# A change to a kernel

A Trainium2 kernel in Tile. Each change is traced through the code before it is run; then its result is given, and at the end why.

## The kernel

This version passes the check below.

~~~python
from collections import deque
from contextlib import ExitStack
from functools import partial
from itertools import count
import concourse.bass as bass
import concourse.tile as tile
from concourse import mybir
from concourse.masks import make_identity
from concourse._compat import with_exitstack
F32 = mybir.dt.float32
U16 = mybir.dt.uint16
AF = mybir.ActivationFunctionType
ALU = mybir.AluOpType
AX = mybir.AxisListType
PSUM = bass.MemoryType.PSUM
DRAM = bass.MemoryType.DRAM
@with_exitstack
def tile_conv_knn_mamba(ctx: ExitStack, tc: tile.TileContext, w: dict, out: bass.AP):
    nc = tc.nc
    x = w["x"]
    NB, C, H, W = x.shape
    L = H * W
    WS = 8
    NN = WS * WS
    K = 9
    KO = K - 1
    NQ = H // WS
    NW = W // WS
    NP = NW // 2
    Q = 512
    QH = Q // 2
    QJ = Q // 128
    O = w["L0_conv_ew"].shape[1]
    NS = w["L1_conv_A_log"].shape[2]
    R = w["L1_conv_dt_w"].shape[1]
    D = w["L1_conv_dt_w"].shape[2]
    NL = w["L1_conv_ln_g"].shape[0]
    NT = w["L1_conv_conv_w"].shape[1]
    HALO = NT - 1
    CB = 64
    NB3 = D // CB
    NPR = NS // 2
    EPS = 1e-5
    assert C == 96 and O == 2 * C and D == 2 * C and WS * W == Q and D == 128 + CB and NN == CB
    const = ctx.enter_context(tc.tile_pool(name="const", bufs=1))
    dram1 = ctx.enter_context(tc.tile_pool(name="dram1", bufs=1, space=DRAM))
    dram = ctx.enter_context(tc.tile_pool(name="dram", bufs=3, space=DRAM))
    ident = const.tile([128, 128], F32, name="ident")
    make_identity(nc, ident)
    cmat = const.tile([C, C], F32, name="cmat")
    nc.vector.tensor_scalar(cmat, ident[:C, :C], -1.0 / C, None, ALU.add)
    node = const.tile([NN, 1], F32, name="node")
    nc.gpsimd.iota(node, pattern=[[0, 1]], base=0, channel_multiplier=1, allow_small_or_imprecise_dtypes=True)
    minus_node = const.tile([NN, 1], F32, name="minus_node")
    nc.vector.tensor_scalar(minus_node, node, -1.0, None, ALU.mult)
    neg1 = const.tile([128, 1], F32, name="neg1")
    nc.vector.memset(neg1, -1.0)
    eps_t = const.tile([128, 1], F32, name="eps_t")
    nc.vector.memset(eps_t, EPS)
    NOH = 2
    ohs = []
    for i in range(NOH):
        oh = const.tile([128, 2, NN, KO], F32, name=f"oh{i}")
        for j in range(2):
            nc.vector.tensor_copy(
                oh[NN:128, j], ident[NN:128, NN:128].unsqueeze(2).to_broadcast([NN, NN, KO])
            )
        ohs.append(oh)
    NHS = 2
    own = const.tile([NN + 1, NN], F32, name="own")
    nc.vector.memset(own, -0.5)
    nc.vector.tensor_copy(own[:NN], ident[:NN, :NN])
    hss = []
    for i in range(NHS):
        hs = const.tile([NN + 1, NW, NN], F32, name=f"hs{i}")
        nc.vector.tensor_scalar(hs[:NN], ident[:NN, :NN].unsqueeze(1).to_broadcast([NN, NW, NN]), -1e30, None, ALU.mult)
        hss.append(hs)
    def load(name, shape, src):
        t = const.tile(shape, F32, name=name)
        nc.sync.dma_start(out=t, in_=src)
        return t
    def column(name, key, n=1):
        src = w[key].rearrange("(n p o) -> p n o", n=n, o=1)
        return load(name, [C, n, 1], src)
    def compact(name, src):
        t = const.tile([128, 2], F32, name=name)
        src = src.rearrange("(p o) -> p o", o=1)
        nc.scalar.dma_start(out=t[:, 0:1], in_=src[:128])
        for h in range(2):
            nc.scalar.dma_start(out=t[h * CB : (h + 1) * CB, 1:2], in_=src[128:])
        return t
    def rows(name, src, n):
        t = const.tile([128, 3, n], F32, name=name)
        nc.vector.memset(t, 0.0)
        nc.scalar.dma_start(out=t[:, 0, :], in_=src[:128])
        for h in range(2):
            nc.scalar.dma_start(out=t[h * CB : (h + 1) * CB, 1 + h, :], in_=src[128:])
        return t
    fc1T = load("fc1T", [C, C], w["L0_conv_fc1_w"])
    fc1_b, fc1_s, fc1_t = (column(f"fc1_{k}", f"L0_conv_fc1_{k}") for k in "bst")
    ewT = load("ewT", [C, 2, O], w["L0_conv_ew"].rearrange("(j p) o -> p j o", p=C))
    e_b, e_s, e_t = (compact(f"e{k}", w[f"L0_conv_e{k}"]) for k in "bst")
    fc2T = rows("fc2T", w["L0_conv_fc2_w"], C)
    fc2_b, fc2_s, fc2_t = (column(f"fc2_{k}", f"L0_conv_fc2_{k}") for k in "bst")
    with tc.tile_pool(name="scales", bufs=1) as sp:
        srow = sp.tile([128, C], F32, name="fc2_srow")
        nc.sync.dma_start(out=srow, in_=w["L0_conv_fc2_s"].unsqueeze(0).to_broadcast([128, C]))
        nc.vector.tensor_tensor(fc2T, fc2T, srow.unsqueeze(1).to_broadcast([128, 3, C]), ALU.mult)
    for bb, ss, tt in ((fc1_b, fc1_s, fc1_t), (e_b, e_s, e_t), (fc2_b, fc2_s, fc2_t)):
        nc.vector.tensor_tensor(bb, bb, ss, ALU.mult)
        nc.vector.tensor_tensor(bb, bb, tt, ALU.add)
    ewd = const.tile([C, O], F32, name="ewd")
    nc.vector.tensor_tensor(ewd, ewT[:, 0, :], ewT[:, 1, :], ALU.subtract)
    ew1 = ewT[:, 0, :]
    ew2 = ewT[:, 1, :]
    dup = ident.rearrange("p (h c) -> p h c", h=2)
    fold = const.tile([128, CB], F32, name="fold")
    nc.vector.tensor_tensor(fold, dup[:, 0], dup[:, 1], ALU.add)
    bsel = const.tile([128, NPR, 128], F32, name="bsel")
    nc.vector.tensor_copy(
        bsel.rearrange("k p (h c) -> k (p h) c", h=2),
        ident[:, R : R + NS].unsqueeze(2).to_broadcast([128, NS, CB]),
    )
    ones_cc = const.tile([C, C], F32, name="ones_cc")
    nc.vector.memset(ones_cc, 1.0)
    mhalf = const.tile([128, QJ], F32, name="mhalf")
    nc.vector.memset(mhalf, -0.5)
    NDA = 4
    das = [const.tile([128, NB3, Q], F32, name=f"da{i}") for i in range(NDA)]
    zeros = const.tile([128, NB3], F32, name="zeros")
    nc.vector.memset(zeros, 0.0)
    NHN = 2
    hns = []
    for i in range(NHN):
        t = const.tile([128, HALO + Q], F32, name=f"hn{i}")
        nc.vector.memset(t, 1.0)
        hns.append(t)
    dbls = []
    for i in range(2):
        t = const.tile([128, Q], F32, name=f"dbl{i}")
        nc.vector.memset(t, 1.0)
        dbls.append(t)
    conv_in, z_in, conv_b, xproj, dt_w, a_neg, dp_diag, out_w = ([] for _ in range(8))
    with tc.tile_pool(name="setup", bufs=2) as sp, tc.tile_pool(name="setup_ps", bufs=2, space=PSUM) as spp:
        for i in range(NL):
            iw = sp.tile([C, 2 * D], F32, tag="iw", name=f"in_w{i}")
            nc.scalar.dma_start(out=iw, in_=w["L1_conv_in_w"][i])
            g = sp.tile([C, 1], F32, tag="g", name=f"g{i}")
            nc.scalar.dma_start(out=g, in_=w["L1_conv_ln_g"][i].rearrange("(p o) -> p o", o=1))
            lb = sp.tile([C, C + 1], F32, tag="lb", name=f"lb{i}")
            nc.vector.memset(lb, 0.0)
            nc.scalar.dma_start(out=lb[:, C : C + 1], in_=w["L1_conv_ln_b"][i].rearrange("(p o) -> p o", o=1))
            gw = sp.tile([C, 2 * D], F32, tag="gw", name=f"gw{i}")
            nc.vector.tensor_scalar(gw, iw, g, None, ALU.mult)
            cm = sp.tile([C, C + 1], F32, tag="cm", name=f"cm{i}")
            nc.vector.memset(cm, 0.0)
            nc.vector.tensor_copy(cm[:, :C], cmat)
            pb = spp.tile([C + 1, 2 * D], F32, tag="pb", name=f"pb{i}")
            nc.tensor.matmul(pb, lhsT=cm, rhs=gw, start=True, stop=False)
            nc.tensor.matmul(pb, lhsT=lb, rhs=iw, start=False, stop=True)
            wz = const.tile([128, D], F32, name=f"z_in{i}")
            nc.vector.memset(wz, 0.0)
            nc.vector.tensor_copy(wz[: C + 1], pb[:, D:])
            z_in.append(wz)
            cw = sp.tile([C + 1, NT, D], F32, tag="cw", name=f"cw{i}")
            nc.scalar.dma_start(
                out=cw.rearrange("p k d -> p (k d)"),
                in_=w["L1_conv_conv_w"][i].rearrange("k d -> (k d)").unsqueeze(0).to_broadcast([C + 1, NT * D]),
            )
            wc = const.tile([128, NT, D], F32, name=f"conv_in{i}")
            nc.vector.memset(wc, 0.0)
            nc.vector.tensor_tensor(wc[: C + 1], cw, pb[:, :D].unsqueeze(1).to_broadcast([C + 1, NT, D]), ALU.mult)
            conv_in.append(wc)
            conv_b.append(compact(f"conv_b{i}", w["L1_conv_conv_b"][i]))
            xproj.append(rows(f"xproj{i}", w["L1_conv_xproj_w"][i], R + 2 * NS))
            out_w.append(rows(f"out_w{i}", w["L1_conv_out_w"][i], C))
            dw = const.tile([128, D], F32, name=f"dt_w{i}")
            nc.vector.memset(dw, 0.0)
            nc.scalar.dma_start(out=dw[:R], in_=w["L1_conv_dt_w"][i])
            nc.scalar.dma_start(out=dw[R + 2 * NS : R + 2 * NS + 1], in_=w["L1_conv_dt_b"][i].rearrange("(o d) -> o d", o=1))
            dt_w.append(dw)
            an = const.tile([128, NB3, NPR], F32, name=f"a{i}")
            for k in range(NB3):
                for h in range(2):
                    nc.scalar.dma_start(
                        out=an[h * CB : (h + 1) * CB, k, :],
                        in_=w["L1_conv_A_log"][i].rearrange("(k c) (n h) -> h k c n", c=CB, h=2)[h, k],
                    )
            nc.scalar.activation(an, an, AF.Exp)
            nc.vector.tensor_scalar(an, an, -1.0, None, ALU.mult)
            a_neg.append(an)
            dp = compact(f"dp{i}", w["L1_conv_Dp"][i])
            dd = const.tile([128, 2, 128], F32, name=f"dp_diag{i}")
            for j in range(2):
                nc.vector.tensor_scalar(dd[:, j, :], ident, dp[:, j : j + 1], None, ALU.mult)
            dp_diag.append(dd)
    gpT = load("gpT", [C, C], w["L1_conv_gp_w"])
    gp_b = column("gp_b", "L1_conv_gp_b")
    fusT = load("fusT", [C, 2, C], w["L1_conv_fus_w"].rearrange("(j p) o -> p j o", p=C))
    fus_b = column("fus_b", "L1_conv_fus_b")
    bn_g = column("bn_g", "L1_conv_bn_g")
    bn_b = column("bn_b", "L1_conv_bn_b")
    stats = const.tile([C, NB * NQ, nc.vector.BN_STATS_DIM], F32, name="stats")
    x1_d = [dram1.tile([C, L], F32, name=f"x1_d{b}") for b in range(NB)]
    o_d = [dram1.tile([C, L], F32, name=f"o_d{b}") for b in range(NB)]
    main = ExitStack()
    pr = main.enter_context(tc.tile_pool(name="ring", bufs=2))
    pb = main.enter_context(tc.tile_pool(name="ps_b", bufs=1, space=PSUM))
    pd = main.enter_context(tc.tile_pool(name="ps_d", bufs=1, space=PSUM))
    py = main.enter_context(tc.tile_pool(name="ps_y", bufs=1, space=PSUM))
    pm = main.enter_context(tc.tile_pool(name="ps_m", bufs=2, space=PSUM))
    seqs = {}
    between = deque()
    later = [[], []]
    late = []
    turn = count()
    unset = set(range(NDA))
    TABLE = object()
    means = {}
    gcs = {}
    NSEQ = 13
    def half(h):
        return slice(h * CB, (h + 1) * CB)
    closing, opening = [], []
    def apart(products, use):
        closing.append((products, use))
    def close_steps():
        while closing:
            products, use = closing.pop(0)
            opening.append(partial(use, products()))
    def open_steps():
        while opening:
            opening.pop(0)()
    nodes_of = {}
    chosen_of = {}
    def nearest(b, q):
        nm = f"{b}_{q}"
        xr = pr.tile([C, Q], F32, tag="seq", name=f"x_{nm}", bufs=NSEQ)
        seqs[b, q] = xr
        nc.sync.dma_start(out=xr, in_=x[b].rearrange("c h w -> c (h w)")[:, bass.ts(q, Q)])
        yield
        yield
        pf = pm.tile([C, Q], F32, tag="mm", name=f"pf_{nm}")
        nc.tensor.matmul(pf, lhsT=fc1T, rhs=xr, start=True, stop=True)
        y = pr.tile([C, Q], F32, tag="y0", name=f"y_{nm}")
        nodes_of[b, q] = y
        nc.scalar.activation(
            y.rearrange("p (w r c) -> p r w c", w=NW, r=WS),
            pf.rearrange("p (r w c) -> p r w c", r=WS, w=NW),
            AF.Identity,
            bias=fc1_b[:, 0, :],
            scale=fc1_s[:, 0, :],
        )
        yield
        sq = pr.tile([C, Q], F32, tag="sq", name=f"sq_{nm}")
        nc.gpsimd.tensor_tensor(sq, y, y, ALU.mult)
        yield
        ss = pm.tile([C, Q], F32, tag="mm", name=f"ss_{nm}")
        nc.tensor.matmul(ss, lhsT=ones_cc, rhs=sq, start=True, stop=True)
        nc.scalar.copy(sq[0:1], ss[0:1])
        ss_d = dram.tile([1, Q], F32, tag="ss_d", name=f"ssd_{nm}")
        nc.sync.dma_start(out=ss_d, in_=sq[0:1])
        r4 = pr.tile([128, 2, QJ], F32, tag="r4", name=f"r4_{nm}")
        nc.sync.dma_start(out=r4[:, 1], in_=ss_d.rearrange("o (p j) -> (o p) j", j=QJ))
        yield
        yield
        nc.gpsimd.tensor_scalar(r4[:, 0], r4[:, 1], 1e-24, None, ALU.max)
        nc.gpsimd.tensor_tensor(r4[:, 0], r4[:, 0], mhalf, ALU.pow)
        nc.gpsimd.tensor_tensor(r4[:, 1], r4[:, 1], r4[:, 0], ALU.mult)
        nc.gpsimd.tensor_tensor(r4[:, 1], r4[:, 1], r4[:, 0], ALU.mult)
        yield
        r4_d = dram.tile([2, Q], F32, tag="r4_d", name=f"r4d_{nm}")
        nc.sync.dma_start(out=r4_d.rearrange("t (p j) -> p t j", j=QJ), in_=r4[:, 0:2])
        rn = pr.tile([C, Q], F32, tag="rs", name=f"rn_{nm}")
        nc.sync.dma_start(out=rn, in_=r4_d[0:1, :].to_broadcast([C, Q]))
        hs = hss[(b * NQ + q) % NHS]
        nc.sync.dma_start(out=hs[NN : NN + 1].rearrange("o w j -> o (w j)"), in_=r4_d[1:2, :])
        yield
        yield
        xn = pr.tile([C, Q], F32, tag="xn", name=f"xn_{nm}", bufs=1)
        nc.gpsimd.tensor_tensor(xn, y, rn, ALU.mult)
        yield
        sc = pm.tile([128, NP, NN], F32, tag="mm", name=f"sc_{nm}")
        hs4 = hs.rearrange("k (p h) j -> k p h j", h=2)
        for h in range(2):
            nc.tensor.matmul(sc[half(h)], lhsT=own, rhs=hs4[:, :, h, :], start=True, stop=False)
            for p in range(NP):
                nodes = xn[:, bass.ts(2 * p + h, NN)]
                nc.tensor.matmul(sc[half(h), p, :], lhsT=nodes, rhs=nodes, start=False, stop=(p == NP - 1))
        scs = pr.tile([128, NP, NN], F32, tag="scs", name=f"scs_{nm}", bufs=1)
        nc.scalar.copy(scs, sc)
        yield
        idx = pr.tile([128, NP, KO], U16, tag="idx", name=f"idx_{nm}")
        for p in range(NP):
            m1 = pr.tile([128, KO], F32, tag="m1", name=f"m1_{nm}_{p}")
            nc.vector.max(m1, scs[:, p, :])
            nc.vector.max_index(idx[:, p, :], m1, scs[:, p, :])
            if p + 1 < NP:
                yield
        idx_d = dram.tile([NP, 128, KO], U16, tag="idx_d", name=f"idxd_{nm}")
        nc.sync.dma_start(out=idx_d.rearrange("p i k -> i p k"), in_=idx)
        chosen_of[b, q] = idx_d
    def edges(b, q):
        nm = f"{b}_{q}"
        y = nodes_of.pop((b, q))
        idx_d = chosen_of.pop((b, q))
        for hf in range(2):
            idb = pr.tile([NN, NP, NN * KO], U16, tag="idb", name=f"idb_{nm}_{hf}", bufs=1)
            nc.sync.dma_start(
                out=idb.rearrange("j w n -> j (w n)"),
                in_=idx_d.rearrange("(s p) i k -> s (p i k)", s=2)[hf : hf + 1].to_broadcast([NN, NP * NN * KO]),
            )
            yield
            for p in (1, 0):
                ohj = ohs[p][0:NN].rearrange("j w i k -> j w (i k)")
                numbers = idb[:, 2 * p : 2 * p + 2, :]
                if p == 0:
                    nc.gpsimd.tensor_scalar(ohj, numbers, node, None, ALU.is_equal)
                else:
                    nc.scalar.activation(ohj, numbers, AF.Abs, bias=minus_node)
                    nc.scalar.activation(ohj, ohj, AF.Relu, bias=1.0, scale=-1.0)
                yield
            vus = []
            for p in range(2):
                pv = pm.tile([128, 2, O], F32, tag="mm", name=f"pv_{nm}_{hf}_{p}")
                for h in range(2):
                    nodes = y[:, bass.ts(4 * hf + 2 * p + h, NN)]
                    nc.tensor.matmul(pv[0:NN, h, :], lhsT=nodes, rhs=ew2, start=True, stop=True)
                    nc.tensor.matmul(pv[NN:128, h, :], lhsT=nodes, rhs=ewd, start=True, stop=True)
                vu = pr.tile([128, 2, O], F32, tag="vu", name=f"vu_{nm}_{hf}_{p}")
                nc.scalar.copy(vu, pv)
                vus.append(vu)
                yield
            if hf == 0:
                hqa = pr.tile([128, Q], F32, tag="hqa", name=f"hqa_{nm}", bufs=1)
                hqb = pr.tile([128, QH], F32, tag="hqb", name=f"hqb_{nm}", bufs=1)
                hqa4 = hqa.rearrange("p (r w c) -> p w r c", r=WS, w=NW)
                hqb4 = hqb.rearrange("p (r w c) -> p w r c", r=WS, w=NP)
            for p in range(2):
                ohw = [ohs[p][:, h].rearrange("j i k -> j (i k)") for h in range(2)]
                at = next(turn) % NDA
                g3 = das[at]
                unset.add(at)
                for part in range(3):
                    t = pm.tile([128, Q], F32, tag="mm", name=f"t_{nm}_{hf}_{p}_{part}")
                    if part < 2:
                        nc.tensor.matmul(t, lhsT=vus[p][:, part, :128], rhs=ohw[part], start=True, stop=True)
                    else:
                        for h in range(2):
                            nc.tensor.matmul(
                                t[half(h)], lhsT=vus[p][:, h, 128:], rhs=ohw[h], start=True, stop=True
                            )
                    g = g3[:, part, :]
                    j = part // 2
                    nc.scalar.activation(g, t, AF.Gelu, bias=e_b[:, j : j + 1], scale=e_s[:, j : j + 1])
                    w2 = 2 * hf + p
                    later[1].append(
                        partial(
                            nc.vector.tensor_reduce,
                            hqb4[:, w2] if part == 2 else hqa4[:, 2 * w2 + part],
                            g.rearrange("p (r c k) -> p r c k", r=WS, k=KO),
                            AX.X,
                            ALU.max,
                        )
                    )
                if p == 0:
                    yield TABLE
            if hf == 1:
                t = pm.tile([128, Q], F32, tag="mm", name=f"ta_{nm}")
                nc.tensor.matmul(t, lhsT=ew1[:, :128], rhs=y, start=True, stop=True)
                sa = pr.tile([128, Q], F32, tag="sa", name=f"sa_{nm}", bufs=1)
                nc.scalar.activation(
                    sa.rearrange("p (r w c) -> p r w c", r=WS, w=NW),
                    t.rearrange("p (w r c) -> p r w c", r=WS, w=NW),
                    AF.Gelu,
                    bias=e_b[:, 0:1],
                    scale=e_s[:, 0:1],
                )
                t = pm.tile([128, QH], F32, tag="mm", name=f"tb_{nm}")
                y4 = y.rearrange("c (p h i) -> c h p i", h=2, i=NN)
                for h in range(2):
                    nc.tensor.matmul(t[half(h)], lhsT=ew1[:, 128:], rhs=y4[:, h], start=True, stop=True)
                sb = pr.tile([128, QH], F32, tag="sb", name=f"sb_{nm}", bufs=1)
                nc.scalar.activation(
                    sb.rearrange("p (r w c) -> p r w c", r=WS, w=NP),
                    t.rearrange("p (w r c) -> p r w c", r=WS, w=NP),
                    AF.Gelu,
                    bias=e_b[:, 1:2],
                    scale=e_s[:, 1:2],
                )
            nc.scalar.preload_act_table_set("natural_log_exp_and_others")
            yield
            yield
        yield
        late.append(partial(nc.vector.tensor_tensor, hqa, hqa, sa, ALU.max))
        late.append(partial(nc.vector.tensor_tensor, hqb, hqb, sb, ALU.max))
        yield
        xr = seqs[b, q]
        def product():
            pf = pm.tile([C, Q], F32, tag="mm", name=f"pf2_{nm}")
            nc.tensor.matmul(pf, lhsT=fc2T[:, 0, :], rhs=hqa, start=True, stop=False)
            pf4 = pf.rearrange("o (r p h c) -> o h r p c", r=WS, h=2, c=WS)
            for h in range(2):
                nc.tensor.matmul(
                    pf4[:, h],
                    lhsT=fc2T[:, 1 + h, :],
                    rhs=hqb.rearrange("k (r p c) -> k r p c", r=WS, c=WS),
                    start=False,
                    stop=(h == 1),
                )
            return pf
        apart(product, lambda pf: nc.vector.scalar_tensor_tensor(xr, pf, fc2_b[:, 0, :], xr, ALU.add, ALU.add))
        yield
        nc.sync.dma_start(out=x1_d[b][:, bass.ts(q, Q)], in_=xr)
        if q == 0:
            means[b] = pr.tile([C, NQ], F32, tag="mean", name=f"mean_{b}")
        nc.vector.reduce_sum(means[b][:, q : q + 1], xr, AX.X)
        yield
    def pooled(b):
        mean = pr.tile([C, 1], F32, tag="mean1", name=f"mean1_{b}")
        nc.vector.reduce_sum(mean, means.pop(b), AX.X)
        yield
        pg = pm.tile([C, 1], F32, tag="mm", name=f"pg_{b}")
        nc.tensor.matmul(pg, lhsT=gpT, rhs=mean, start=True, stop=True)
        yield
        gp = pr.tile([C, 1], F32, tag="gp", name=f"gp_{b}")
        nc.scalar.activation(gp, pg, AF.Relu, bias=gp_b[:, 0, :], scale=1.0 / L)
        yield
        gc = pr.tile([C, 1], F32, tag="gc", name=f"gc_{b}")
        def product():
            ps = pm.tile([C, 1], F32, tag="mm", name=f"pg2_{b}")
            nc.tensor.matmul(ps, lhsT=fusT[:, 1, :], rhs=gp, start=True, stop=True)
            return ps
        apart(product, lambda ps: nc.vector.tensor_tensor(gc, ps, fus_b[:, 0, :], ALU.add))
        yield
        gcs[b] = gc
    items = [(b, i, k) for b in range(NB) for i in range(NL) for k in range(NQ)]
    NI = len(items)
    made = {}
    carried = {}
    def norm(n):
        b, i, k = items[n]
        nm = f"{b}_{i}_{k}"
        seq = seqs[b, k]
        hn = hns[n % NHN]
        if k == 0:
            nc.gpsimd.memset(hn[:, :HALO], 0.0)
        else:
            nc.gpsimd.tensor_copy(hn[:, :HALO], hns[(n - 1) % NHN][:, Q:])
        pc = pm.tile([C, Q], F32, tag="mm", name=f"pc_{nm}")
        nc.tensor.matmul(pc, lhsT=cmat, rhs=seq, start=True, stop=True)
        sq = pr.tile([C, Q], F32, tag="sq", name=f"sqv_{nm}")
        nc.scalar.activation(sq, pc, AF.Square)
        yield
        ps = pm.tile([C, Q], F32, tag="mm", name=f"pvar_{nm}")
        nc.tensor.matmul(ps, lhsT=ones_cc, rhs=sq, start=True, stop=True)
        rs = pr.tile([C, Q], F32, tag="rs", name=f"rs_{nm}")
        nc.scalar.activation(rs, ps, AF.Ln, bias=eps_t[:C], scale=1.0 / C)
        nc.scalar.activation(rs, rs, AF.Exp, scale=-0.5)
        yield
        nc.gpsimd.tensor_tensor(hn[:C, HALO:], seq, rs, ALU.mult)
    def prelude(n):
        b, i, k = items[n]
        nm = f"{b}_{i}_{k}"
        hn = hns[n % NHN]
        xc = pr.tile([128, Q + QH], F32, tag="xc", name=f"xc_{nm}")
        z = pr.tile([128, Q + QH], F32, tag="z", name=f"z_{nm}", bufs=4)
        def project(wt, taps, part, out, bias):
            ps = pm.tile([128, QH if part else Q], F32, tag="mm", name=f"pj{part}_{nm}_{taps}")
            for t in range(taps):
                off = HALO + 1 - taps + t
                if part == 0:
                    nc.tensor.matmul(
                        ps, lhsT=wt[:, t, :128], rhs=hn[:, off : off + Q], start=(t == 0), stop=(t == taps - 1)
                    )
                    continue
                for h in range(2):
                    nc.tensor.matmul(
                        ps[half(h)],
                        lhsT=wt[:, t, 128:],
                        rhs=hn[:, off + h * QH : off + (h + 1) * QH],
                        start=(t == 0),
                        stop=(t == taps - 1),
                    )
            nc.scalar.activation(out[:, Q:] if part else out[:, :Q], ps, AF.Silu, bias=bias)
        project(conv_in[i], NT, 0, xc, conv_b[i][:, 0:1])
        yield TABLE
        project(conv_in[i], NT, 1, xc, conv_b[i][:, 1:2])
        for part in range(2):
            project(z_in[i].unsqueeze(1), 1, part, z, 0.0)
        nc.scalar.preload_act_table_set("natural_log_exp_and_others")
        yield
        dbl = dbls[n % 2]
        ps = pm.tile([R + 2 * NS, Q], F32, tag="mm", name=f"pd_{nm}")
        nc.tensor.matmul(ps, lhsT=xproj[i][:, 0, :], rhs=xc[:, :Q], start=True, stop=False)
        for h in range(2):
            nc.tensor.matmul(
                ps[:, bass.ts(h, QH)], lhsT=xproj[i][:, 1 + h, :], rhs=xc[:, Q:], start=False, stop=(h == 1)
            )
        nc.scalar.copy(dbl[: R + 2 * NS], ps)
        yield
        c_d = dram.tile([NS, Q], F32, tag="c_d", name=f"cd_{nm}")
        nc.sync.dma_start(out=c_d, in_=dbl[R + NS : R + 2 * NS, :])
        e = pr.tile([128, Q + QH], F32, tag="e", name=f"e_{nm}", bufs=1)
        rl = pr.tile([128, Q + QH], F32, tag="rl", name=f"rl_{nm}", bufs=1)
        va = pm.tile([128, Q], F32, tag="mm", name=f"pdta_{nm}")
        nc.tensor.matmul(va, lhsT=dt_w[i][:, :128], rhs=dbl, start=True, stop=True)
        vb = pm.tile([128, QH], F32, tag="mm", name=f"pdtb_{nm}")
        for h in range(2):
            nc.tensor.matmul(
                vb[half(h)], lhsT=dt_w[i][:, 128:], rhs=dbl[:, bass.ts(h, QH)], start=True, stop=True
            )
        for v, cols in ((va, slice(0, Q)), (vb, slice(Q, Q + QH))):
            nc.scalar.activation(e[:, cols], v, AF.Abs)
            nc.scalar.activation(rl[:, cols], v, AF.Relu)
        yield
        nc.scalar.activation(e, e, AF.Exp, scale=-1.0)
        s1 = pr.tile([128, Q + QH], F32, tag="s1", name=f"s1_{nm}", bufs=1)
        nc.scalar.activation(s1, e, AF.Identity, bias=1.0)
        ln = pr.tile([128, Q + QH], F32, tag="ln", name=f"ln_{nm}", bufs=1)
        nc.scalar.activation(ln, s1, AF.Ln)
        nc.scalar.activation(s1, s1, AF.Identity, bias=neg1)
        yield
        nc.gpsimd.tensor_tensor(e, e, s1, ALU.subtract)
        yield
        nc.gpsimd.tensor_tensor(ln, ln, e, ALU.add)
        yield
        nc.gpsimd.tensor_tensor(ln, ln, rl, ALU.add)
        yield
        delta = pr.tile([128, NB3, Q], F32, tag="delta", name=f"delta_{nm}")
        doubled(delta, ln)
        u = pr.tile([128, NB3, Q], F32, tag="u", name=f"u_{nm}")
        nc.gpsimd.tensor_tensor(s1, ln, xc, ALU.mult)
        made[n] = (xc, z, dbl, c_d, delta, u)
        yield
        doubled(u, s1)
    def doubled(t, src):
        for h in range(2):
            for k in range(2):
                nc.sync.dma_start(out=t[half(h), k, :], in_=src[half(k), :Q])
            for k in range(2):
                nc.sync.dma_start(out=t[half(h), 2, bass.ts(k, QH)], in_=src[half(k), Q:])
    def chosen(n, p):
        b, i, k = items[n]
        nm = f"{b}_{i}_{k}_{p}"
        _, _, _, c_d, delta, _ = made[n]
        ct = pr.tile([128, Q], F32, tag="ct", name=f"ct_{nm}", bufs=4)
        for h in range(2):
            nc.sync.dma_start(out=ct[half(h)], in_=c_d[2 * p + h : 2 * p + h + 1, :].to_broadcast([CB, Q]))
        at = next(turn) % NDA
        da = das[at]
        if at in unset:
            nc.scalar.copy(da[:, :, 0], zeros)
            unset.remove(at)
        for c in range(NB3):
            nc.scalar.activation(da[:, c, 1:Q], delta[:, c, 1:], AF.Exp, scale=a_neg[i][:, c, p : p + 1])
        return ct, da
    def carry(n):
        _, i, _ = items[n]
        first = pr.tile([128, NB3, NPR], F32, tag="first", name=f"first_{n}")
        carried[n] = first
        d0 = made[n][4][:, :, 0:1].to_broadcast([128, NB3, NPR])
        nc.gpsimd.tensor_tensor(first, a_neg[i], d0, ALU.mult)
        yield
        nc.scalar.activation(first, first, AF.Exp)
        yield
        for part in range(2):
            cols = bass.ts(part, NPR // 2)
            nc.gpsimd.tensor_tensor(first[:, :, cols], first[:, :, cols], state[:, :, cols], ALU.mult)
            yield
            yield
    def bcast(n, p):
        bt = pb.tile([128, Q], F32, tag="bt", name=f"bt_{n}_{p}")
        nc.tensor.matmul(bt, lhsT=bsel[:, p, :], rhs=made[n][2], start=True, stop=True)
        return bt
    def times_b(n, p, bt):
        db = pd.tile([128, NB3, Q], F32, tag="db", name=f"db_{n}_{p}")
        nc.vector.tensor_tensor(db, made[n][5], bt.unsqueeze(1).to_broadcast([128, NB3, Q]), ALU.mult)
        return db
    def folded(n, p, hb, y):
        i = items[n][1]
        xc = made[n][0]
        if p == 0:
            nc.tensor.matmul(y[0], lhsT=dp_diag[i][:, 0, :], rhs=xc[:, :Q], start=True, stop=False)
            nc.tensor.matmul(y[1], lhsT=dp_diag[i][:, 1, :], rhs=xc[:, Q:], start=True, stop=False)
        for h in range(2):
            nc.tensor.matmul(y[0][half(h)], lhsT=fold, rhs=hb[:, h, :], start=False, stop=(p == NPR - 1))
        for h in range(2):
            nc.tensor.matmul(
                y[1][half(h)], lhsT=fold, rhs=hb[:, 2, bass.ts(h, QH)], start=False, stop=(p == NPR - 1)
            )
    def gate(n, y):
        z = made[n][1]
        nc.vector.tensor_tensor(z[:, :Q], z[:, :Q], y[0], ALU.mult)
        nc.vector.tensor_tensor(z[:, Q:], z[:, Q:], y[1], ALU.mult)
    def tail(n):
        b, i, k = items[n]
        nm = f"{b}_{i}_{k}"
        seq = seqs[b, k]
        z = made[n][1]
        def product():
            po = pm.tile([C, Q], F32, tag="mm", name=f"pow_{nm}")
            nc.tensor.matmul(po, lhsT=out_w[i][:, 0, :], rhs=z[:, :Q], start=True, stop=False)
            for h in range(2):
                nc.tensor.matmul(
                    po[:, bass.ts(h, QH)], lhsT=out_w[i][:, 1 + h, :], rhs=z[:, Q:], start=False, stop=(h == 1)
                )
            return po
        apart(product, lambda po: nc.vector.tensor_tensor(seq, seq, po, ALU.add))
        del made[n]
        if i == NL - 1:
            yield
            yield
            po = pm.tile([C, Q], F32, tag="mm", name=f"po_{nm}")
            nc.tensor.matmul(po, lhsT=fusT[:, 0, :], rhs=seq, start=True, stop=True)
            o = pr.tile([C, Q], F32, tag="xn", name=f"o_{nm}", bufs=1)
            nc.scalar.activation(o, po, AF.Identity, bias=gcs[b])
            yield
            yield
            nc.vector.bn_stats(stats[:, b * NQ + k, :], o)
            nc.sync.dma_start(out=o_d[b][:, bass.ts(k, Q)], in_=o)
    def drain(*several):
        several = list(several)
        while several:
            open_steps()
            several = [g for g in several if next(g, several) is not several]
            close_steps()
            for rest in (*later, late):
                while rest:
                    rest.pop(0)()
        open_steps()
    main.enter_context(tc.manual_schedule())
    drain(nearest(0, 0))
    for q in range(NQ):
        drain(*([nearest(0, q + 1)] if q + 1 < NQ else []), *([edges(0, q)] if q < NQ - 2 else []))
    for n in range(2):
        drain(norm(n))
        drain(prelude(n))
    AHEAD = 2
    order = [(n, p) for n in range(NI) for p in range(NPR)]
    coming = deque(order)
    soon = {}
    def ahead():
        if coming:
            t = coming.popleft()
            soon[t] = chosen(*t)
    def step_on(several):
        kept = False
        for steps in list(several):
            step = next(steps, several)
            kept = kept or step is TABLE
            if step is several:
                several.remove(steps)
        return kept
    for _ in range(AHEAD):
        ahead()
    bt = bcast(*order[0])
    db = times_b(*order[0], bt)
    going, preps = [edges(0, NQ - 2)], []
    held = False
    state = y = behind = None
    near_row = NQ
    edge_row = NQ - 1
    for _ in range(3):
        next(going[0])
    for m, (n, p) in enumerate(order):
        b, i, k = items[n]
        nm = f"{b}_{i}_{k}"
        after = order[m + 1] if m + 1 < len(order) else None
        if n % 2 == 1 and p == 5 and near_row < NB * NQ:
            going.append(nearest(*divmod(near_row, NQ)))
            near_row += 1
        if n % 2 == 1 and p == 5 and edge_row < NB * NQ:
            going.append(edges(*divmod(edge_row, NQ)))
            edge_row += 1
        between.extend(later[0])
        later = [later[1], []]
        if p == 0 and k == 0:
            state = pr.tile([128, NB3, NPR], F32, tag="state", name=f"state_{nm}")
        if p == 0 and i == 0 and k == 5:
            going.append(pooled(b))
        if p == 0 and n + 2 < NI:
            going.insert(0, norm(n + 2))
        if p == 4 and n + 2 < NI:
            preps.append(prelude(n + 2))
        if p == 5 and k + 1 < NQ:
            going.append(carry(n + 1))
        ct, da = soon.pop((n, p))
        if after is not None:
            bt = bcast(*after)
        if p == 1 and n:
            gate(n - 1, y)
        if p == 6 and n:
            going.append(tail(n - 1))
        open_steps()
        if p == 2:
            ahead()
        held = step_on(going)
        if p != 4:
            held |= step_on(preps)
            close_steps()
        if between and p not in (0, 1):
            between.popleft()()
        if k:
            nc.vector.tensor_tensor(db[:, :, 0], db[:, :, 0], carried[n][:, :, p], ALU.add)
        if between and p not in (0, 1):
            between.popleft()()
        while late:
            late.pop(0)()
        hb = pr.tile([128, NB3, Q], F32, tag="hb", name=f"hb_{nm}_{p}", bufs=3)
        nc.vector.tensor_tensor_scan(*(t.rearrange("p c q -> p (c q)") for t in (hb, da, db)), 0.0, ALU.mult, ALU.add)
        if after is not None:
            db = times_b(*after, bt)
        if p == 4:
            ahead()
            held |= step_on(preps)
            close_steps()
        if behind is not None:
            if p == 1:
                y = [
                    py.tile([128, Q], F32, tag="ya", name=f"ya_{nm}"),
                    py.tile([128, QH], F32, tag="yb", name=f"yb_{nm}"),
                ]
            folded(*behind, y)
        if k + 1 < NQ:
            nc.gpsimd.tensor_copy(state[:, :, p : p + 1], hb[:, :, Q - 1 : Q])
        nc.gpsimd.tensor_tensor(hb, hb, ct.unsqueeze(1).to_broadcast([128, NB3, Q]), ALU.mult)
        behind = (n, p, hb)
        while not held and len(soon) < AHEAD and coming:
            ahead()
    folded(*behind, y)
    gate(NI - 1, y)
    drain(*going, tail(NI - 1))
    main.close()
    mv = const.tile([C, nc.vector.BN_AGGR_DIM], F32, name="mv")
    nc.vector.bn_aggr(mv, stats.rearrange("p n s -> p (n s)"))
    gain = const.tile([C, 1], F32, name="gain")
    nc.scalar.activation(gain, mv[:, 1:2], AF.Sqrt, bias=eps_t[:C])
    nc.vector.reciprocal(gain, gain)
    nc.vector.tensor_tensor(gain, gain, bn_g[:, 0, :], ALU.mult)
    shift = const.tile([C, 1], F32, name="shift")
    nc.vector.tensor_tensor(shift, mv[:, 0:1], gain, ALU.mult)
    nc.vector.tensor_tensor(shift, bn_b[:, 0, :], shift, ALU.subtract)
    F = L // 2
    with tc.tile_pool(name="bn", bufs=3) as pn:
        for b in range(NB):
            for h in range(2):
                cols = bass.ts(h, F)
                o = pn.tile([C, F], F32, tag="o", name=f"bo_{b}_{h}")
                nc.sync.dma_start(out=o, in_=o_d[b][:, cols])
                r = pn.tile([C, F], F32, tag="r", name=f"br_{b}_{h}")
                nc.sync.dma_start(out=r, in_=x1_d[b][:, cols])
                nc.scalar.activation(o, o, AF.Identity, bias=shift, scale=gain)
                nc.vector.tensor_tensor(o, o, r, ALU.add)
                nc.scalar.dma_start(out=out[b].rearrange("c h w -> c (h w)")[:, cols], in_=o)
_SWAPPED = ("L1_conv_conv_w",)
_TRANSPOSED = ("L0_conv_fc1_w", "L0_conv_ew", "L0_conv_fc2_w", "L1_conv_gp_w", "L1_conv_fus_w")
def kernel(**inputs):
    import numpy as np
    import concourse.bacc as bacc
    from concourse.bass_utils import run_bass_kernel_spmd
    nc = bacc.Bacc("TRN2", target_bir_lowering=False, num_devices=1)
    arrays, aps = {}, {}
    for name, a in inputs.items():
        a = np.asarray(a)
        a = np.swapaxes(a, 1, 2) if name in _SWAPPED else a.T if name in _TRANSPOSED else a
        a = np.ascontiguousarray(a)
        arrays[f"in_{name}"] = a
        aps[name] = nc.dram_tensor(f"in_{name}", a.shape, mybir.dt.from_np(a.dtype), kind="ExternalInput").ap()
    out = nc.dram_tensor("out", arrays["in_x"].shape, F32, kind="ExternalOutput").ap()
    with tile.TileContext(nc) as tc:
        tile_conv_knn_mamba(tc, aps, out)
    r = run_bass_kernel_spmd(nc, [arrays], core_ids=[0])
    return r.results[0]["out"]
~~~

## The check

Each version is built for the chip and then run in the instruction-level simulator with its race detector on. The run must end, and the outputs must be finite and agree with the reference within bounds. A version can fail by a data race, a semaphore race, a deadlock, NaN or inf, wrong values, a read of memory that it has not written, or a refusal by the build. The simulator fills memory that was never written with NaN and refuses most reads of bytes that still belong to an earlier tile. Tile gives a tile its slot at its first write; tiles of one tag take their slots in the order in which the code first writes them, while other ready work may be reordered; a deadlock over slots is found when the kernel is built.

## Change 1, to the kernel above

~~~diff
--- before.py
+++ after.py
@@ -688,33 +688,35 @@
         ct, da = soon.pop((n, p))
         if after is not None:
             bt = bcast(*after)
+        if k:
+            nc.vector.tensor_tensor(db[:, :, 0], db[:, :, 0], carried[n][:, :, p], ALU.add)
         if p == 1 and n:
             gate(n - 1, y)
+        elif opening:
+            open_steps()
+        elif between and p not in (0, 1):
+            between.popleft()()
+        open_steps()
+        hb = pr.tile([128, NB3, Q], F32, tag="hb", name=f"hb_{nm}_{p}", bufs=3)
+        nc.vector.tensor_tensor_scan(*(t.rearrange("p c q -> p (c q)") for t in (hb, da, db)), 0.0, ALU.mult, ALU.add)
         if p == 6 and n:
             going.append(tail(n - 1))
-        open_steps()
         if p == 2:
             ahead()
         held = step_on(going)
-        if p != 4:
-            held |= step_on(preps)
-            close_steps()
-        if between and p not in (0, 1):
-            between.popleft()()
-        if k:
-            nc.vector.tensor_tensor(db[:, :, 0], db[:, :, 0], carried[n][:, :, p], ALU.add)
+        if p == 4:
+            ahead()
+        held |= step_on(preps)
+        close_steps()
         if between and p not in (0, 1):
             between.popleft()()
         while late:
-            late.pop(0)()
-        hb = pr.tile([128, NB3, Q], F32, tag="hb", name=f"hb_{nm}_{p}", bufs=3)
-        nc.vector.tensor_tensor_scan(*(t.rearrange("p c q -> p (c q)") for t in (hb, da, db)), 0.0, ALU.mult, ALU.add)
+            if between:
+                between.popleft()()
+            else:
+                late.pop(0)()
         if after is not None:
             db = times_b(*after, bt)
-        if p == 4:
-            ahead()
-            held |= step_on(preps)
-            close_steps()
         if behind is not None:
             if p == 1:
                 y = [
~~~

### Trace

1. The hunk, in order.
   - The `k` carry add on `db[:, :, 0]` (PSUM tag `db`) moves up, ahead of `gate`.
   - A chain `gate / elif opening: open_steps() / elif between: popleft` is added, followed by a plain `open_steps()`.
   - `hb` and its scan (reading `da`, `db`) move ahead of `tail`, `ahead()` and `step_on(going)`.
   - The first of the two `between` pops now exists only when nothing is in `opening`.
   - `step_on(preps)` and `close_steps()` run at one place for all p, with `ahead()` before them at p == 4. `times_b` now follows them.
   - The `late` loop empties `between` first.

2. Names and sizes. `p == 6` with `bass.ts(part, NPR // 2)` fits NPR = 8. `WS * W == Q` gives W = 64 and NW = 8. H is not printed as a number; a square input gives NQ = 8. No tile shape, tag or `bufs` changes. PSUM stays at bt 1, db 3, ya 1, yb 1, mm 2, which is 8 banks.

3. Is `carried[n]` complete when read before `step_on(going)`? `carry(n+1)` is appended at p = 5 of n. The trips are: p5 multiply by `d0`, p6 Exp, p7 columns 0..3 times `state`, next n p0 a bare yield, p1 columns 4..7.
   - The add at (n+1, p=0) reads column 0, finished one trip earlier at p7.
   - The add at p = 4 reads column 4, finished at p1. Column 3 belongs to the first half.
   - Columns 0..3 of `state` were written at the ends of p0..p3 of n, before p7 reads them. Columns 4..7 were written by the end of p7, before p1 of n+1 reads them, and are not overwritten until p4.
   - With k = 0 the add is skipped, and `carry` is created only for `k + 1 < NQ`. The moved read is covered.

4. Does the scan still see the right `db`? `db` is rebound only by `db = times_b(*after, bt)`, which remains after the scan. With one slot for `db`, the new tile is first written after the scan that reads the old one was emitted. `bt` likewise: `bcast` comes before the scan, `times_b` after it, one of each per trip. The carry add now often sits right before the scan on VectorE. The Trainium skill warns that same-engine read after write needs a semaphore; both go through tracked tiles, for which Tile generates the waits.

5. Order of `da` slots. `turn` is taken by `chosen` and by `edges`. Steady trips in the new code, calling chosen for p "c_p":
   - p2: `ahead()` gives c4 = slot x; edges then take A = x+1. The yielded TABLE sets `held`.
   - p3: edges take B = x+2; refill gives c5 = x+3.
   - p4: `ahead()` gives c6 = slot x again.
   - p5: refill c7 = x+1. p6: refill c0' = x+2. p7: c1' = x+3.
   
   c6 overwrites the `da` of c4 at p4. The scan of p4 is emitted before that `ahead()`, both before and after the change. A reuses c1's slot and B reuses c2's; those scans are out by p1 and p2. `held` is computed from the same steps in the same trips, and `soon` never runs empty: p2 and p4 each have the extra `ahead()`.

6. Can a deferred reduce be emitted after its `das` buffer has been overwritten? This is the sharp question, because a trip may now pop only one. Edges start at (odd n, p5); step 6 falls on the next n at p2, step 7 at p3, steps 14 and 15 on the n after at p2 and p3. The edges primed by three `next` calls hit step 6 at n = 0, p2, the same phase. The three reduces of A enter `between` at the top of p4, B's three at the top of p5. Needed: A's three out before the refill at the end of p5, all six before the refill at the end of p6.

7. With `opening` empty at p4, p5, p6: p4 pops 2 (3 to 1), p5 pops 2 (4 to 2), p6 pops 2 (2 to 0). The second pop comes before the `while not held` refill. That is exactly enough, with no spare trip for the even n (first half, `hf == 0`).

8. When is `opening` non-empty? Each `apart` caller in turn:
   - `tail`, appended at p6, closes at p6 and opens at p7.
   - `edges` step 19: step 18 is odd n p6, so step 19 is p7, opening at the next p0.
   - `pooled`, appended at p0 of i = 0, k = 5: its fourth step is p3, so it opens at p4 and costs one pop.
   
   The last is the only hit inside p4..p6. With NQ = 8, n = b·NL·8 + 5 is odd, hence the `hf == 1` phase. There p4 pops 1 and p5 pops 2, making 3: A is out before c7. B's three remain at p6. In that same trip step 18 fills `late`, and the new loop empties `between` before `late`, ahead of the refill. So B is out before c0' overwrites it. Even n never meets `pooled`, so the tight case of step 7 stands.

9. Do `late` maxima still follow the reduces of `hqa` and `hqb`? At odd n, p6 both halves' reduces are popped or in `between`; `later` has been shifted twice since p3. The loop takes `between` first, then `late`. The product reading `hqa` is closed at p7.

10. `opening` products hold `mm` slots (two). Each is closed after all steps of a trip and read by `open_steps()` of the next trip, before `step_on(going)` writes another `mm` tile; only `bcast` (`ps_b`) and `chosen` lie between. At p1, `gate` runs and the plain `open_steps()` follows. Step 20 of edges reads `xr` at p0 after the open, and `gcs[b]` is set at p4 after it. No slot cycle appears.

11. `hb` has three slots: hb(m-1) is read by `folded` in trip m and hb(m-2) was read in trip m-1, so hb(m) takes that of m-3, all of whose readers are emitted. `gate(n-1, y)` at p1 still precedes the new `ya`/`yb`. `prelude` gets one step per trip from p4: step 9, setting `made`, is p4 of the next n, before `carry` at p5 and `chosen(n, 0)` at p6. `u` is doubled at p5, before `times_b` at p7. The prologue and final `drain` are unchanged, and edges rows run out well before the last item if NL is several layers.

12. Weighing: the riskiest access is the `chosen` write into the `das` slot holding B's Gelu output while its reduce is deferred, in the trips of `pooled`. It is closed by `between.popleft()()` inside `while late`, and in other trips by the count 2 + 2 + 2. The remaining doubt is the unprinted H, since an odd NQ would shift the parity if NL is odd too. The forecast is that this version passes.

Verdict before the run: it passes the check (chance of passing: 87 in 100).

### Result

The version passed the check.

## Why change 1 passed

A near version read memory that it had not written, or went out of bounds:

~~~text
RuntimeError: Attempt to read data for sbuf tensor hqb_1_0_2987 (id: 415) accessed memory that's potentially conflicting with
  - hqb_0_7_2315 (line 336, id: 339)
~~~

From that version to this one:

~~~diff
--- before.py
+++ after.py
@@ -712,5 +712,8 @@
             between.popleft()()
         while late:
-            late.pop(0)()
+            if between:
+                between.popleft()()
+            else:
+                late.pop(0)()
         if after is not None:
             db = times_b(*after, bt)
~~~

The rule comes from the code. `nc.vector.tensor_tensor, hqb, hqb, sb, ALU.max`, queued in `late`, reads all of `hqb`, so every deferred `tensor_reduce` into `hqb4[:, w2]` must be emitted first.

The tight place is n = 5, where `pooled(0)` meets `edges(1, 0)`, started at n = 3, p 5. Its last two Gelu groups come at n = 5, p 2 and p 3, and their reduces enter `between` three at p 4 and three at p 5. At p 4 `opening` holds `pooled`'s product, so only one reduce is popped, leaving 2. At p 5, 5 become 3. At p 6 two pops leave 1: part 2 of the last group, the writer of `hqb4[:, 3]`. In that trip `edges` fills `late`.

In the near version `late.pop(0)()` ran regardless, so the maximum was emitted before that last quarter of `hqb_1_0` was written. With `bufs=1` those bytes still belonged to `hqb_0_7`, the pair the message names. Here `if between: between.popleft()()` inside `while late` emits the remaining reduce first. It also puts that reduce ahead of the `chosen` refill of its `das` slot at the end of p 6. That second hazard was not run on its own.

On a chip. No chip run of this version is shown, and a pass in the simulator leaves that open.

The trace in hindsight. Step 8 decided it, with step 9: the `pooled` trip costs one pop, and the new loop empties `between` before `late`. Recounted, "B's three remain at p6" holds on entry; two ordinary pops leave one for the loop. Two details are false and change nothing. Step 10 says that only `bcast` and `chosen` lie between `close_steps()` and the next `open_steps()`; `times_b` and `folded` lie there too, but they write the `db`, `ya` and `yb` tiles, not `mm`. Step 9 says that `later` has been shifted twice since p 3; by p 6 it has been shifted three times, and the second shift, at p 5, had already moved the last three reduces into `between`. Step 12 ranks the `das` refill as riskiest, while the near run met the unwritten quarter of `hqb` first, the order that step 9 covers. Steps 2, 8 and 12 rested on the unprinted H. The names `hqb_0_7` and `hqb_1_0` agree with NQ = 8 and settle the parity doubt.

To carry over. When a change lets a deferred-work queue drain more slowly in some trips, count what is left in the trip where its consumer is emitted, including trips where an unrelated helper takes a pop. Check that the consumer's loop empties the producers first.
